# A change to a kernel

A Trainium2 kernel in raw Bass. Each change is traced through the code before it is run; then its result is given, and at the end why.

## The inputs

From the reference program:

~~~python
kernel_name = 'mk_early_fusion_d4_tok_img1024_r4_73052e'
~~~

The reference program's inputs, by name, type and shape:

~~~text
x: float32 [32, 3, 96, 96]
txt: float32 [32, 77, 256]
L0_tok_W: float32 [256, 768]
L0_tok_b: float32 [256]
L0_tok_cls_token: float32 [1, 1, 256]
L0_tok_pos_embedding: float32 [1, 37, 256]
L0_attn_Wq: float32 [256, 256]
L0_attn_Wk: float32 [256, 256]
L0_attn_Wv: float32 [256, 256]
L0_attn_Wp: float32 [256, 256]
L0_attn_bp: float32 [256]
L0_attn_Wr: float32 [16, 16, 128]
L0_attn_br: float32 [16, 128]
L0_ffn_gate_w: float32 [8, 256]
L0_ffn_gate_b: float32 [8]
L0_ffn_expert_bias: float32 [8]
L0_ffn_w1: float32 [8, 256, 1024]
L0_ffn_b1: float32 [8, 1024]
L0_ffn_w2: float32 [8, 1024, 256]
L0_ffn_b2: float32 [8, 256]
L1_attn_w_q: float32 [256, 256]
L1_attn_s_q: float32 []
L1_attn_b_q: float32 [256]
L1_attn_w_k: float32 [256, 256]
L1_attn_s_k: float32 []
L1_attn_b_k: float32 [256]
L1_attn_w_v: float32 [256, 256]
L1_attn_s_v: float32 []
L1_attn_b_v: float32 [256]
L1_attn_w_o: float32 [256, 256]
L1_attn_s_o: float32 []
L1_attn_b_o: float32 [256]
L1_ffn_attn_norm_w: float32 [256]
L1_ffn_ffn_norm_w: float32 [256]
L1_ffn_wq: float32 [256, 256]
L1_ffn_wk: float32 [64, 256]
L1_ffn_wv: float32 [64, 256]
L1_ffn_wo: float32 [256, 256]
L1_ffn_gate_w: float32 [8, 256]
L1_ffn_expert_w: float32 [8, 256, 256]
L2_attn_Wq: float32 [256, 256]
L2_attn_Wf: float32 [256, 256]
L2_attn_Wi: float32 [256, 256]
L2_attn_Wo: float32 [256, 256]
L2_ffn_w_gate: float32 [1024, 256]
L2_ffn_w_up: float32 [1024, 256]
L2_ffn_w_down: float32 [256, 1024]
L3_attn_Wq: float32 [256, 256]
L3_attn_Wk: float32 [256, 256]
L3_attn_Wv: float32 [256, 256]
L3_attn_Wo: float32 [256, 256]
L3_attn_lambda_q1: float32 [8]
L3_attn_lambda_k1: float32 [8]
L3_attn_lambda_q2: float32 [8]
L3_attn_lambda_k2: float32 [8]
L3_attn_subln_w: float32 [16]
L3_ffn_gate_w: float32 [8, 256]
L3_ffn_w1: float32 [8, 256, 256]
L3_ffn_w2: float32 [8, 256, 256]
~~~

## The kernel

This version passes the check below. Parts that the changes do not touch are left out, as marked.

~~~python
import math
from contextlib import ExitStack
import numpy as np
import concourse.bass as bass
# ... lines 5 to 10 stand in the diff
P = 128
NI = 96
PATCH = 16
NPATCH = (NI // PATCH) ** 2
CLS = 1 + NPATCH
NTXT = 77
T = CLS + NTXT
B = 32
D = 256
KD = D // P
G = 4
NG = B // G
N = G * T
H = 16
DH = D // H
E = 8
FF = 1024
KT = 3 * PATCH * PATCH // P
BANK = 512
ROUND = 1.5 * 2.0 ** 23
def flat(ap):
    return ap.rearrange("p a b -> p (a b)")
class Link:
    def __init__(self, eng, sem, i=0, per=0):
        self.eng, self.sem, self.base, self.per, self.n = eng, sem, i * per, per, 0
    def after(self, ins):
        ins.then_inc(self.sem, 1)
        self.n += 1
        self.eng.wait_ge(self.sem, self.base + self.n)
    def end(self):
        assert self.per in (0, self.n), (self.per, self.n)
class Core:
    def __init__(self, nc, stack):
        self.nc, self.in_use = nc, []
        self.resid = self.sb(stack, "resid", [P, B, D])
        self.moments = self.sb(stack, "moments", [P, B, 2])
        self.rstd = self.sb(stack, "rstd", [P, B])
        self.ident = self.sb(stack, "ident", [P, P])
        self.ones = self.sb(stack, "ones", [P, P])
    def sb(self, stack, name, shape, dt=F32):
        return stack.enter_context(self.nc.sbuf_tensor(name, shape, dt))
    def banks(self, stack, name, n, dt=F32):
        return stack.enter_context(self.nc.psum_tensor(name, [P, n, BANK], dt))
    def sems(self, names, phase):
        made = [self.nc.alloc_semaphore(f"{phase}_{n}") for n in names.split()]
        self.in_use += made
        return made
# ... lines 58 to 69 left out
def stats(eng, link, six, tiles):
    eng.memset(six[0:1, 0, 8:9], 0.0)
    for n, (src, _) in enumerate(tiles):
        last = eng.bn_stats(six[:T, n, 0:6], src)
# ... lines 74 to 76 left out
        last = eng.bn_aggr(six[:T, n, 6:8], six[:T, n, 0:6])
    link.after(last)
    eng.memset(six[0:1, 0, 8:9], 0.0)
    for n, (_, dst) in enumerate(tiles):
        last = eng.tensor_copy(dst, six[:T, n, 6:8])
    return last
def constants(c):
    (zero, made) = c.sems("zero made", "const")
    with c.nc.Block() as block:
        @block.vector
        def _(dve):
            dve.memset(c.ones[:], 1.0)
        @block.gpsimd
        def _(pool):
            pool.memset(c.ident[:], 0.0).then_inc(zero, 1)
            pool.wait_ge(zero, 1)
            pool.affine_select(out=c.ident[:], in_=c.ident[:], compare_op=ALU.not_equal, fill=1.0,
                               base=0, pattern=[[-1, P]], channel_multiplier=1).then_inc(made, 1)
            pool.wait_ge(made, 1)
def inverse_deviation(c, eps, ph):
    added, rooted, inverted = c.sems("added rooted inverted", ph + "_rstd")
    with c.nc.Block() as block:
        @block.vector
        def _(dve):
            dve.tensor_scalar(c.rstd[:T, :], c.moments[:T, :, 1], eps, None, ALU.add).then_inc(added, 1)
            dve.wait_ge(rooted, 1)
            dve.reciprocal(c.rstd[:T, :], c.rstd[:T, :]).then_inc(inverted, 1)
            dve.wait_ge(inverted, 1)
        @block.scalar
        def _(act):
            act.wait_ge(added, 1)
            act.activation(c.rstd[:T, :], c.rstd[:T, :], ACT.Sqrt).then_inc(rooted, 1)
def tokens(c, a):
    nc = c.nc
    with ExitStack() as st:
        patches = c.sb(st, "patches", [P, 2, KT, G, CLS])
        weight = c.sb(st, "tok_w", [P, KT, D])
        base = c.sb(st, "tok_base", [P, D])
        first = c.sb(st, "tok_first", [P, D])
        six = c.sb(st, "tok_six", [P, G, 9])
        acc = c.banks(st, "tok_acc", 4)
        (text_in, fixed_in, cls_in, patch_in0, patch_in1, summed, based, acc_free, link_s) = c.sems(
# ... lines 119 to 122 left out
            def _(sp):
                sp.dma_start(weight[:], a["tok_w"]).then_inc(fixed_in, 16)
                sp.dma_start(base[:CLS, :], a["tok_pos"]).then_inc(fixed_in, 16)
                sp.dma_start(first[:CLS, :], row(a["tok_b"], CLS)).then_inc(fixed_in, 16)
                sp.wait_ge(fixed_in, 48)
                sp.dma_start(first[0:1, :], a["tok_cls"]).then_inc(cls_in, 16)
                with sp.Fori(0, NG // 2) as i:
                    for u in range(2):
                        sp.wait_ge(summed, 2 * i + u + 1)
                        sp.dma_start(patches[:, u], a["patches"][bass.ds(2 * i + u, 1)].rearrange(
                            "a p k g c -> p (a k) g c")).then_inc(patch_in[u], 16)
            @block.scalar
            def _(act):
                act.dma_start(c.resid[CLS:T, :, :], a["txt"]).then_inc(text_in, 16)
# ... lines 137 to 176 left out
        def _(sp):
            sp.dma_start(out.rearrange("b t d -> t b d"), c.resid[:T, :, :]).then_inc(stored, 16)
            sp.wait_ge(stored, 16)
def normalize(dve, c, z, g, scale=None):
    for j in range(G):
        b = G * g + j
        last = dve.tensor_scalar(z[:T, j, :], c.tile(b), c.mean(b),
                                 c.scale(b) if scale is None else scale[:T, bass.ds(b, 1)],
                                 ALU.subtract, ALU.mult)
    return last
# ... lines 187 to 197 left out
def token_product(pe, out, xt, weight, bias=None, ones=None):
# ... lines 199 to 206 left out
def add_to_residual(dve, c, y, g):
    for j in range(G):
        b = G * g + j
        last = dve.tensor_tensor(c.tile(b), y[:T, j // 2, j % 2 * D:(j % 2 + 1) * D], c.tile(b), ALU.add)
    return last
def tile_stats(dve, c, link, six, g):
    return stats(dve, link, six, [(c.tile(G * g + j), flat(c.moments[:T, bass.ds(G * g + j, 1), :]))
# ... lines 214 to 219 left out
def random_feature_attention(c, a):
    nc = c.nc
    inverse_deviation(c, 1e-5, "rff")
    with ExitStack() as st:
# ... lines 224 to 231 left out
        zt = c.sb(st, "rff_zt", [P, KD, N])
# ... lines 233 to 245 left out
        six = c.sb(st, "rff_six", [P, G, 9])
# ... lines 247 to 255 left out
        with nc.Block() as block:
            @block.sync
            def _(sp):
                for w, name in ((wq, "rff_wq"), (wk, "rff_wk"), (wv, "rff_wv"), (wp, "rff_wp"),
                                (br, "rff_br"), (bp, "rff_bp")):
                    sp.dma_start(w[:], a[name]).then_inc(w_in, 16)
                sp.wait_ge(cleared, 1)
                for s in range(P // DH):
                    sp.dma_start(wr[DH * s:DH * (s + 1), s:H:P // DH, :], a["rff_wr"][:, s:H:P // DH, :])\
                      .then_inc(wr_in, 16)
            @block.tensor
            def _(pe):
# ... lines 268 to 271 left out
                with pe.Fori(0, NG) as g:
# ... lines 273 to 321 left out
                    token_product(pe, pp[:, 0:2], ot, wp, bp, c.ones).then_inc(y_sum, 1)
            @block.scalar
            def _(act):
                act.sem_inc(waves_ready, 2)
                act.wait_ge(fixed, 1)
                with act.Fori(0, NG) as g:
                    act.wait_ge(zt_sum, g + 1)
                    act.activation(zt[:], pg[:, :, :N], ACT.Copy).then_inc(zt_ready, 1)
# ... lines 330 to 345 left out
            def _(dve):
                dve.memset(wr[:], 0.0).then_inc(cleared, 1)
# ... lines 348 to 350 left out
                dve.wait_ge(w_in, 96)
# ... lines 352 to 359 left out
                dve.sem_inc(done, 1)
                dve.sem_inc(pair_ready, 2)
                with dve.Fori(0, NG) as g:
                    link = Link(dve, link_s, g, H + 5)
                    normalize(dve, c, z, g).then_inc(z_ready, 1)
# ... lines 365 to 377 left out
                    for h in range(H):
# ... lines 379 to 381 left out
                        link.after(dve.tensor_scalar(rounded[:, h % 2], angle, br[:, h:h + 1], ROUND,
                                                     ALU.add, ALU.add))
                        last = dve.scalar_tensor_tensor(less[:, h % 2], rounded[:, h % 2], ROUND, angle,
                                                        ALU.subtract, ALU.subtract)
                        last.then_inc(less_ready, 1)
                        if h % 4 == 2 and h >= 6:
                            keep_mix(h // 4 - 1)
                        if h >= 1:
                            keep_pair(h - 1)
                    keep_pair(H - 1)
                    keep_mix(H // 4 - 1)
                    dve.wait_ge(mix_ready, 4 * g + 4)
                    link.after(dve.tensor_scalar(inverse[:T], mixed[:T, :, :, DH], 1e-6 * RFF, None, ALU.add))
                    link.after(dve.reciprocal(inverse[:T], inverse[:T]))
                    dve.tensor_tensor(o[:T].rearrange("p j (h d) -> p h j d", h=H), mixed[:T, :, :, 0:DH],
                                      inverse[:T].unsqueeze(3).to_broadcast([T, H, G, DH]), ALU.mult)\
                       .then_inc(o_ready, 1)
                    dve.wait_ge(y_sum, g + 1)
                    link.after(add_to_residual(dve, c, pp[:, 0:2], g))
# ... lines 401 to 409 stand in the diff
    with ExitStack() as st:
        wg = c.sb(st, r.ph + "_wg", [P, KD, E])
        extra = c.sb(st, r.ph + "_extra", [P, 2, E])
        norm = c.sb(st, r.ph + "_norm", [P, KD])
        z = c.sb(st, r.ph + "_z", [P, 2, G, D])
        zt = c.sb(st, r.ph + "_zt", [P, 2, KD, N])
        pt = c.banks(st, r.ph + "_pt", 4)
        pl = c.banks(st, r.ph + "_pl", 2)
        (w_in, z_ready, zt_sum, zt_ready, copied, logits_sum, logits_ready, link_s) = c.sems(
            "w_in z_ready zt_sum zt_ready copied logits_sum logits_ready link", r.ph + "_gather")
        names = [w_gate] + list(gate_biases) + ([w_norm] if w_norm else [])
        with nc.Block() as block:
            @block.sync
            def _(sp):
                sp.dma_start(wg[:], a[w_gate]).then_inc(w_in, 16)
                for n, name in enumerate(gate_biases):
                    sp.dma_start(extra[:T, n, :], row(a[name], T)).then_inc(w_in, 16)
                if w_norm:
                    sp.dma_start(norm[:], a[w_norm]).then_inc(w_in, 16)
            @block.tensor
            def _(pe):
                pe.sem_inc(zt_sum, 2)
                pe.sem_inc(logits_sum, 2)
                pe.wait_ge(w_in, 16 * len(names))
                with pe.Fori(0, NG // 2) as i:
                    for u in range(2):
                        n = 2 * i + u
                        pe.wait_ge(z_ready, n + 1)
                        pe.wait_ge(zt_ready, n + 1)
                        to_features(pe, c, pt[:, 2 * u:2 * u + 2], z[:, u]).then_inc(zt_sum, 1)
                        pe.wait_ge(zt_ready, n + 3)
                        pe.wait_ge(logits_ready, n + 1)
                        for j in range(G):
                            for k in range(KD):
                                last = pe.matmul(pl[:T, u, j * E:(j + 1) * E], zt[:, u, k, j * T:(j + 1) * T],
                                                 wg[:, k, :], start=k == 0, stop=k == KD - 1)
                        last.then_inc(logits_sum, 1)
            @block.scalar
            def _(act):
                act.sem_inc(zt_ready, 2)
                act.wait_ge(w_in, 16 * len(names))
                with act.Fori(0, NG // 2) as i:
                    for u in range(2):
# ... lines 453 to 459 stand in the diff
                        last.then_inc(zt_ready, 1)
            @block.gpsimd
            def _(pool):
                pool.sem_inc(copied, 2)
# ... lines 464 to 471 stand in the diff
                dve.wait_ge(w_in, 16 * len(names))
                link = Link(dve, link_s)
                def logits(n, u):
                    dve.wait_ge(logits_sum, n + 3)
                    dst = r.share[:T, bass.ds(G * n, G), :]
                    src = pl[:T, u, :G * E].rearrange("p (j e) -> p j e", j=G)
                    bias = [extra[:T, m:m + 1, :].to_broadcast([T, G, E]) for m in range(len(gate_biases))]
                    if bias:
                        dve.tensor_tensor(dst, src, bias[0], ALU.add).then_inc(logits_ready, 1)
                        dve.wait_ge(logits_ready, n + 3)
                        for m in bias[1:]:
                            dve.tensor_tensor(dst, dst, m, ALU.add)
                    else:
                        dve.tensor_scalar(dst, src, 0.0, None, ALU.add).then_inc(logits_ready, 1)
# ... lines 486 to 491 stand in the diff
def ranks(dve, link, r, above, tie, before, rank):
    mine = r.share[:T].unsqueeze(3).to_broadcast([T, B, E, E])
    other = r.share[:T].unsqueeze(2).to_broadcast([T, B, E, E])
    dve.tensor_tensor(above[:T], other, mine, ALU.is_gt)
    link.after(dve.tensor_tensor(tie[:T], other, mine, ALU.is_equal))
    link.after(dve.tensor_tensor(tie[:T], tie[:T],
                                 before[:T].unsqueeze(1).to_broadcast([T, B, E, E]), ALU.mult))
    link.after(dve.tensor_tensor(above[:T], above[:T], tie[:T], ALU.add))
    link.after(dve.tensor_reduce(rank[:T], above[:T], AX.X, ALU.add))
def lower_index(pool, made, before):
    pool.memset(before[:], 1.0).then_inc(made, 1)
# ... lines 503 to 561 stand in the diff
    flat_share = r.share[:T].rearrange("p b e -> p (b e)")
    with ExitStack() as st:
        w1 = c.sb(st, r.ph + "_w1", [P, 2, KD, nf * P])
        w2 = c.sb(st, r.ph + "_w2", [P, 2, nf, D])
        b1 = c.sb(st, r.ph + "_b1", [P, 2, nf])
        loads = 3 if bias else 2
        inner = c.sb(st, r.ph + "_inner", [P, 2, nf, N])
        ph = c.banks(st, r.ph + "_ph", 4)
        py = c.banks(st, r.ph + "_py", 4)
        (w_in0, w_in1, inner_sum, inner_ready, y_sum, added) = c.sems(
            "w_in0 w_in1 inner_sum inner_ready y_sum added", r.ph + "_experts")
        w_in = (w_in0, w_in1)
        with nc.Block() as block:
            @block.sync
            def _(sp):
                with sp.Fori(0, E // 2) as i:
                    for v in range(2):
                        sp.wait_ge(y_sum, NG * (2 * i + v + 1))
                        sp.dma_start(w1[:, v], a[w1n][bass.ds(2 * i + v, 1)].rearrange(
                            "a p k f -> p (a k) f")).then_inc(w_in[v], 16)
                        if bias:
                            sp.dma_start(b1[:, v], a[bias][bass.ds(2 * i + v, 1)].rearrange(
                                "a p f -> p (a f)")).then_inc(w_in[v], 16)
                        sp.dma_start(w2[:, v], a[w2n][bass.ds(2 * i + v, 1)].rearrange(
                            "a p k f -> p (a k) f")).then_inc(w_in[v], 16)
            @block.tensor
            def _(pe):
                pe.sem_inc(y_sum, 2 * NG)
                with pe.Fori(0, E // 2) as i:
                    for v in range(2):
                        with pe.Fori(0, NG // 2) as q:
                            for u in range(2):
                                n = NG * (2 * i + v) + 2 * q + u
                                if u == 0:
                                    pe.wait_ge(w_in[v], 16 * loads * (i + 1))
                                for f in range(nf):
                                    bank = (nf * u + f) % 4
                                    pe.wait_ge(inner_ready, nf * n + f + 1)
                                    for k in range(KD):
                                        last = pe.matmul(ph[:, bank, :N], w1[:, v, k, f * P:(f + 1) * P],
                                                         r.zt[:, k, bass.ds(N * (2 * q + u), N)],
                                                         start=k == 0, stop=k == KD - 1)
                                    last.then_inc(inner_sum, 1)
                                pe.wait_ge(added, n + 1)
                                for j in range(G):
                                    for f in range(nf):
                                        if j == 0:
                                            pe.wait_ge(inner_ready, nf * n + f + 5)
# ... lines 610 to 612 left out
                                last.then_inc(y_sum, 1)
            @block.scalar
            def _(act):
                act.sem_inc(inner_ready, 4)
                with act.Fori(0, E // 2) as i:
                    for v in range(2):
                        with act.Fori(0, NG // 2) as q:
                            for u in range(2):
                                n = NG * (2 * i + v) + 2 * q + u
                                if bias and u == 0:
                                    act.wait_ge(w_in[v], 16 * loads * (i + 1))
                                act.wait_ge(y_sum, 2 * NG + n - 1)
                                for f in range(nf):
                                    act.wait_ge(inner_sum, nf * n + f + 1)
                                    act.activation(inner[:, u, f, :], ph[:, (nf * u + f) % 4, :N], func,
                                                   bias=b1[:, v, f:f + 1] if bias else 0.0).then_inc(inner_ready, 1)
            @block.vector
            def _(dve):
                dve.sem_inc(added, 2)
                with dve.Fori(0, E // 2) as i:
                    for v in range(2):
                        with dve.Fori(0, NG // 2) as q:
                            for u in range(2):
                                n = NG * (2 * i + v) + 2 * q + u
                                dve.wait_ge(y_sum, 2 * NG + n + 1)
                                dve.wait_ge(added, n + 2)
                                for j in range(G):
                                    b = G * (2 * q + u) + j
                                    last = dve.scalar_tensor_tensor(
                                        c.tile(b), py[:T, 2 * u + j // 2, j % 2 * D:(j % 2 + 1) * D],
                                        flat_share[:, bass.ds(E * b + 2 * i + v, 1)], c.tile(b),
                                        ALU.mult, ALU.add)
                                last.then_inc(added, 1)
def all_stats(c, ph):
    with ExitStack() as st:
        six = c.sb(st, ph + "_six", [P, G, 9])
        link_s, done = c.sems("link done", ph + "_stats")
        with c.nc.Block() as block:
            @block.vector
            def _(dve):
                dve.sem_inc(done, 1)
                with dve.Fori(0, NG) as g:
                    link = Link(dve, link_s, g, 2)
                    dve.wait_ge(done, g + 1)
                    tile_stats(dve, c, link, six, g).then_inc(done, 1)
                    link.end()
# ... lines 659 to 670 stand in the diff
        self.ph, self.dm, self.kv, self.scale, self.causal = ph, dm, kv, scale, causal
        self.affine, self.norm, self.differential, self.keep = affine, norm, differential, keep
NX = 16
LAMBDA_INIT = 0.8 - 0.6 * math.exp(-0.3 * 12)
LARGEST = float(np.finfo(np.float32).max)
def softmax_attention(c, a, s):
    nc = c.nc
    ph, dm = s.ph, s.dm
    maps = D // dm
    nr = G * maps // NX
    nh = P // dm
    share = maps // H
    with ExitStack() as st:
# ... lines 684 to 697 left out
        scale2 = c.sb(st, ph + "_scale2", [P, B])
        z = c.sb(st, ph + "_z", [P, G, D])
        zt = c.sb(st, ph + "_zt", [P, KD, N])
# ... lines 701 to 706 left out
        pt = c.sb(st, ph + "_pt", [P, 2, NX, T])
# ... lines 708 to 713 left out
        six = c.sb(st, ph + "_six", [P, G, 9])
# ... lines 715 to 717 left out
        (w_in, own_made, fixed, prep_s, lam_sum, lam_exp, z_ready, zt_sum, zt_ready, qk_sum, qk_ready, v_sum,
         v_ready, masked, score_sum, less_ready, exp_ready, turned, kept, mix_sum, mix_ready, square_ready,
         root_ready, o_ready, ot_sum, ot_ready, y_sum, done, link_s) = c.sems(
# ... lines 721 to 738 left out
        with nc.Block() as block:
            @block.sync
            def _(sp):
                for dst, src in loads:
                    sp.dma_start(dst, src).then_inc(w_in, 16)
            @block.gpsimd
            def _(pool):
                pool.memset(own[:], 1.0).then_inc(own_made, 1)
                pool.memset(future[:], 0.0).then_inc(own_made, 1)
                pool.tensor_copy(identh[:], c.ident[:]).then_inc(own_made, 1)
                pool.wait_ge(own_made, 3)
                pool.affine_select(out=own[:], in_=own[:], compare_op=ALU.is_ge, fill=0.0, base=0,
                                   pattern=[[-dm, nh]], channel_multiplier=1).then_inc(own_made, 1)
                pool.affine_select(out=future[:], in_=future[:], compare_op=ALU.is_ge, fill=-1e30, base=0,
                                   pattern=[[0, 4], [-1, T]], channel_multiplier=1).then_inc(own_made, 1)
                pool.wait_ge(own_made, 5)
                pool.affine_select(out=own[:], in_=own[:], compare_op=ALU.is_ge, fill=0.0, base=dm - 1,
                                   pattern=[[dm, nh]], channel_multiplier=-1).then_inc(own_made, 1)
# ... lines 757 to 769 left out
            def _(pe):
                pe.sem_inc(score_sum, 2)
                pe.sem_inc(mix_sum, 2)
                pe.wait_ge(w_in, 16 * len(loads))
                pe.wait_ge(own_made, 6)
                with pe.Fori(0, NG) as g:
                    pe.wait_ge(z_ready, g + 1)
# ... lines 777 to 801 left out
                    def turn(n, q):
# ... lines 803 to 840 left out
            def _(act):
# ... lines 842 to 848 left out
                with act.Fori(0, NG) as g:
# ... lines 850 to 855 left out
                    for n, dst in enumerate((qt, kt)):
                        for m in range(KD):
                            if s.affine:
                                last = act.activation(dst[:, m, :], ps[:, 2 * n + m, :N], ACT.Identity,
                                                      bias=fore[:, n, m:m + 1], scale=factors[:, n:n + 1])
# ... lines 861 to 1005 left out
def weigh_two(c, r):
    with ExitStack() as st:
        above, tie = (c.sb(st, f"two_{n}", [P, B, E, E]) for n in ("above", "tie"))
        rank, taken = (c.sb(st, f"two_{n}", [P, B, E]) for n in ("rank", "taken"))
        before = c.sb(st, "two_before", [P, E, E])
        most, total = (c.sb(st, f"two_{n}", [P, B]) for n in ("most", "total"))
        made, link_s, less_ready, exp_ready = c.sems("made link less_ready exp_ready", "two")
        with c.nc.Block() as block:
            @block.gpsimd
            def _(pool):
                lower_index(pool, made, before)
            @block.scalar
            def _(act):
                act.wait_ge(less_ready, 1)
                act.activation(r.share[:T], r.share[:T], ACT.Exp).then_inc(exp_ready, 1)
# ... lines 1021 to 1035 left out
def linear_experts(c, r, a, name):
# ... lines 1037 to 1039 left out
    with ExitStack() as st:
        w = c.sb(st, r.ph + "_w", [P, KD, E * D])
        py = c.banks(st, r.ph + "_py", 8)
        w_in, y_sum, added = c.sems("w_in y_sum added", r.ph + "_experts")
        with nc.Block() as block:
            @block.sync
            def _(sp):
                sp.dma_start(w[:], a[name]).then_inc(w_in, 16)
            @block.tensor
            def _(pe):
                pe.wait_ge(w_in, 16)
                with pe.Fori(0, E) as e:
                    for n in range(pairs):
                        pe.wait_ge(added, pairs * e + n + 1)
                        for j in range(2):
                            b = 2 * n + j
                            for k in range(KD):
                                last = pe.matmul(py[:T, n % 8, j * D:(j + 1) * D], r.zt[:, k, b * T:(b + 1) * T],
                                                 w[:, k, bass.ds(D * e, D)], start=k == 0, stop=k == KD - 1)
                        last.then_inc(y_sum, 1)
# ... lines 1060 to 1072 left out
def grouped_block(c, a):
    inverse_deviation(c, 1e-5, "gqa")
    with ExitStack() as st:
        inner = c.sb(st, "gqa_inner", [P, B, D])
# ... lines 1077 to 1080 left out
            def _(dve):
                dve.tensor_tensor(c.rstd[:T, :], c.moments[:T, :, 0], c.moments[:T, :, 0], ALU.mult).then_inc(squared, 1)
                dve.wait_ge(squared, 1)
                dve.tensor_tensor(c.moments[:T, :, 1], c.moments[:T, :, 1], c.rstd[:T, :], ALU.add)\
                   .then_inc(squared, 1)
                dve.wait_ge(squared, 2)
# ... lines 1087 to 1102 left out
def route_by_threshold(c, r):
    nc = c.nc
    with ExitStack() as st:
        above, tie = (c.sb(st, f"cap_{n}", [P, B, E, E]) for n in ("above", "tie"))
        rank, value, at_least, equal = (c.sb(st, f"cap_{n}", [P, B, E]) for n in ("rank", "value", "at_least", "equal"))
        places, runs, totals = (c.sb(st, f"cap_{n}", [P, E, B]) for n in ("places", "runs", "totals"))
        before = c.sb(st, "cap_before", [P, E, E])
        earlier = c.sb(st, "cap_earlier", [P, P])
        most = c.sb(st, "cap_most", [P, B])
        count, level, step, trial, room = (c.sb(st, f"cap_{n}", [P, E]) for n in ("count", "level", "step", "trial", "room"))
        pc = c.banks(st, "cap_pc", 3)
        made, link_s, less_ready, exp_ready, counted, summed, counted2, summed2, marked, prefixed, scan_s = c.sems(
            "made link less_ready exp_ready counted summed counted2 summed2 marked prefixed scan", "cap")
# ... lines 1116 to 1120 left out
            def _(pool):
                lower_index(pool, made, before)
                pool.memset(earlier[:], 1.0).then_inc(made, 1)
                pool.wait_ge(made, 3)
                pool.affine_select(out=earlier[:], in_=earlier[:], compare_op=ALU.is_gt, fill=0.0, base=0,
                                   pattern=[[1, P]], channel_multiplier=-1).then_inc(made, 1)
            @block.scalar
            def _(act):
                act.wait_ge(less_ready, 1)
                act.activation(r.share[:T], r.share[:T], ACT.Exp).then_inc(exp_ready, 1)
            @block.tensor
            def _(pe):
                with pe.Fori(0, steps) as i:
                    pe.wait_ge(counted, i + 1)
                    pe.matmul(pc[:, 0, :E], c.ones[:T, :], count[:T, :], start=True, stop=True).then_inc(summed, 1)
                pe.wait_ge(counted2, 1)
                pe.matmul(pc[:, 0, :E], c.ones[:T, :], count[:T, :], start=True, stop=True).then_inc(summed2, 1)
                pe.wait_ge(made, 4)
                pe.wait_ge(marked, 1)
                marks = equal[:T].rearrange("p b e -> p (b e)")
                pe.matmul(pc[:T, 1, :B * E], earlier[:T, :T], marks, start=True, stop=True)
                pe.matmul(pc[:T, 2, :B * E], c.ones[:T, :T], marks, start=True, stop=True).then_inc(prefixed, 1)
# ... lines 1143 to 1218 left out
        zt = c.sb(st, "gla_zt", [P, KD, N])
        rows = c.sb(st, "gla_rows", [P, G, 2, D])
        high, total = (c.sb(st, f"gla_{n}", [P, G * 2]) for n in ("high", "total"))
        v = c.sb(st, "gla_v", [P, G, D])
        fall = c.sb(st, "gla_fall", [P, G, D])
        after = c.sb(st, "gla_after", [P, G, D])
# ... lines 1225 to 1232 left out
        six = c.sb(st, "gla_six", [P, G, 9])
# ... lines 1234 to 1245 left out
            def _(sp):
                for dst, name in ((wqf[:, :, :D], "gla_wq"), (wqf[:, :, D:], "gla_wf"), (wv[:], "gla_wv"),
                                  (wo[:], "gla_wo")):
                    sp.dma_start(dst, a[name]).then_inc(w_in, 16)
# ... lines 1250 to 1429 left out
        xt = c.sb(st, "bit_xt", [P, KD, N], BF16)
        size, grid, back, back2 = (c.sb(st, f"bit_{n}", [P, G]) for n in ("size", "grid", "back", "back2"))
        swish = c.sb(st, "bit_swish", [P, 2, FF])
        inner = c.sb(st, "bit_inner", [P, 2, FF])
# ... lines 1434 to 1436 left out
        six = c.sb(st, "bit_six", [P, G, 9])
# ... lines 1438 to 1440 left out
        py = c.banks(st, "bit_py", 2)
# ... lines 1442 to 1447 left out
            def _(sp):
                for n, name in enumerate(("bit_gate", "bit_up", "bit_down")):
                    sp.dma_start(w[:, n, :], a[name].rearrange("p k f -> p (k f)")).then_inc(w_in, 16)
# ... lines 1451 to 1474 left out
                    def turn(j):
                        pe.wait_ge(i_ready, G * g + j + 1)
                        pe.wait_ge(it_ready, G * g + j + 1)
                        for f in range(NF):
                            last = pe.transpose(pi[:, 0, f * P:f * P + T], ih[:T, j % 2, f * P:(f + 1) * P],
                                                identh[:T, :T])
                        last.then_inc(it_sum, 1)
# ... lines 1482 to 1645 left out
~~~

## The check

Each version is built for the chip and then run in the instruction-level simulator with its race detector on. The run must end, and the outputs must be finite and agree with the reference within bounds. A version can fail by a data race, a semaphore race, a deadlock, NaN or inf, wrong values, a read of memory that it has not written, or a refusal by the build. The simulator fills memory that was never written with NaN and refuses most reads of bytes that still belong to an earlier tile. The race detector takes semaphore waits and drains, with what follows from them, as order. Queue order serves between TensorE's matmuls and transposes, except in the row-tile case below; on another engine it does not order a compute instruction's write after an earlier compute instruction's read, whatever the distance. It also counts as data races, when nothing orders them, two engines on one PSUM bank and 32-partition quadrant, reads included; two matmuls from different row tiles of one tiling mode into one bank and quadrant; and two Pool instructions in which different Q7 cores both read or both write the same 16 partitions, the cores being counted from each operand's start partition. A wait on an engine's compute instruction covers its earlier compute instructions. Most reads of SBUF or PSUM bytes last written under another tensor's name are refused, padding included.

## Change 1, to the kernel above

~~~diff
--- before.py
+++ after.py
@@ -5,6 +5,7 @@
 from concourse import mybir
 F32 = mybir.dt.float32
 BF16 = mybir.dt.bfloat16
+I32 = mybir.dt.int32
 ALU = mybir.AluOpType
 ACT = mybir.ActivationFunctionType
 AX = mybir.AxisListType
@@ -401,9 +402,12 @@
                     tile_stats(dve, c, link, six, g).then_inc(done, 1)
                     link.end()
 class Routing:
-    def __init__(self, c, st, ph):
-        self.ph = ph
-        self.zt = c.sb(st, ph + "_zta", [P, KD, B * T])
+    def __init__(self, c, st, ph, rows=False):
+        self.ph, self.rows = ph, rows
+        if rows:
+            self.z = c.sb(st, ph + "_zr", [P, B, D])
+        else:
+            self.zt = c.sb(st, ph + "_zta", [P, KD, B * T])
         self.share = c.sb(st, ph + "_share", [P, B, E])
 def gather_tokens(c, r, z_of, w_gate, gate_biases, w_norm, a):
     nc = c.nc
@@ -453,7 +457,8 @@
                         n = 2 * i + u
                         act.wait_ge(zt_sum, n + 3)
                         act.wait_ge(logits_sum, n + 1)
-                        act.wait_ge(copied, n + 1)
+                        if not r.rows:
+                            act.wait_ge(copied, n + 1)
                         for k in range(KD):
                             last = act.activation(zt[:, u, k, :], pt[:, 2 * u + k, :N], ACT.Copy,
                                                   scale=norm[:, k:k + 1] if w_norm else 1.0)
@@ -464,8 +469,12 @@
                 with pool.Fori(0, NG // 2) as i:
                     for u in range(2):
                         n = 2 * i + u
-                        pool.wait_ge(zt_ready, n + 3)
-                        pool.tensor_copy(r.zt[:, :, bass.ds(N * n, N)], zt[:, u]).then_inc(copied, 1)
+                        if r.rows:
+                            pool.wait_ge(z_ready, n + 1)
+                            pool.tensor_copy(r.z[:T, bass.ds(G * n, G), :], z[:T, u]).then_inc(copied, 1)
+                        else:
+                            pool.wait_ge(zt_ready, n + 3)
+                            pool.tensor_copy(r.zt[:, :, bass.ds(N * n, N)], zt[:, u]).then_inc(copied, 1)
             @block.vector
             def _(dve):
                 dve.sem_inc(logits_ready, 2)
@@ -486,6 +495,8 @@
                 with dve.Fori(0, NG // 2) as i:
                     for u in range(2):
                         dve.wait_ge(zt_sum, 2 * i + u + 1)
+                        if r.rows:
+                            dve.wait_ge(copied, 2 * i + u + 1)
                         z_of(dve, z[:, u], 2 * i + u).then_inc(z_ready, 1)
                     for u in range(2):
                         logits(2 * i + u, u)
@@ -503,59 +514,235 @@
     pool.wait_ge(made, 1)
     pool.affine_select(out=before[:], in_=before[:], compare_op=ALU.is_gt, fill=0.0, base=0,
                        pattern=[[1, E], [-1, E]], channel_multiplier=0).then_inc(made, 1)
-def route_first(c, r, a):
-    nc = c.nc
+S = 256
+NS = S // P
+NB = (B * T + E * (S - 1)) // S
+SMALLEST = 0.5 - 0.5 / S
+class Dispatch:
+    def __init__(self, c, st, ph):
+        self.slot = c.sb(st, ph + "_slot", [P, B], I32)
+        self.expert = c.sb(st, ph + "_expert", [1, NB], I32)
+        self.x = c.nc.dram_tensor(ph + "_xd", (NB * S, D), F32, kind="Internal").ap()
+        self.y = c.nc.dram_tensor(ph + "_yd", (NB * S, D), F32, kind="Internal").ap()
+def route_first(c, r, d):
     with ExitStack() as st:
         above, tie = (c.sb(st, f"first_{n}", [P, B, E, E]) for n in ("above", "tie"))
-        rank = c.sb(st, "first_rank", [P, B, E])
+        rank, chosen, place = (c.sb(st, f"first_{n}", [P, B, E]) for n in ("rank", "chosen", "place"))
+        runs, totals, places = (c.sb(st, f"first_{n}", [P, E, B]) for n in ("runs", "totals", "places"))
         before = c.sb(st, "first_before", [P, E, E])
-        b2 = c.sb(st, "first_b2", [G * E, G, D])
-        chosen = c.sb(st, "first_chosen", [G * E, 2, T])
+        earlier = c.sb(st, "first_earlier", [P, P])
+        blocks, start, end, total = (c.sb(st, f"first_{n}", [P, E]) for n in ("blocks", "start", "end", "total"))
+        number = c.sb(st, "first_number", [1, NB], I32)
+        block_of = c.sb(st, "first_block_of", [1, NB])
+        passed = c.sb(st, "first_passed", [1, NB, E])
+        slot = c.sb(st, "first_slot", [P, B])
+        zero = c.sb(st, "first_zero", [P, D])
         pc = c.banks(st, "first_pc", 2)
-        py = c.banks(st, "first_py", 4)
-        (b2_in, cleared, made, link_s, shared, turned, kept, y_sum, added) = c.sems(
-            "b2_in cleared made link shared turned kept y_sum added", "first")
-        with nc.Block() as block:
+        (made, link_s, shared, prefixed, zero_made, cleared, slotted, sent) = c.sems(
+            "made link shared prefixed zero_made cleared slotted sent", "first")
+        with c.nc.Block() as block:
             @block.sync
             def _(sp):
-                sp.wait_ge(cleared, 1)
-                for j in range(G):
-                    sp.dma_start(b2[j * E:(j + 1) * E, j, :], a["top1_b2"]).then_inc(b2_in, 16)
+                sp.wait_ge(zero_made, 1)
+                sp.dma_start(d.x.rearrange("(p a) f -> p a f", p=P),
+                             zero[:].unsqueeze(1).to_broadcast([P, NB * NS, D])).then_inc(cleared, 16)
             @block.gpsimd
             def _(pool):
-                pool.memset(b2[:], 0.0).then_inc(cleared, 1)
+                pool.memset(zero[:], 0.0).then_inc(zero_made, 1)
                 lower_index(pool, made, before)
+                pool.memset(earlier[:], 1.0).then_inc(made, 1)
+                pool.wait_ge(made, 3)
+                pool.affine_select(out=earlier[:], in_=earlier[:], compare_op=ALU.is_gt, fill=0.0, base=0,
+                                   pattern=[[1, P]], channel_multiplier=-1).then_inc(made, 1)
+                pool.iota(number[:], [[1, NB]], base=0, channel_multiplier=0).then_inc(made, 1)
+                pool.wait_ge(cleared, 16)
+                pool.wait_ge(slotted, 1)
+                for b in range(B):
+                    pool.indirect_dma_start(d.x, bass.IndirectOffsetOnAxis(ap=d.slot[:T, b:b + 1], axis=0),
+                                            r.z[:T, b, :], None).then_inc(sent, 16)
+                pool.wait_ge(sent, 16 * B)
+            @block.tensor
+            def _(pe):
+                pe.wait_ge(made, 4)
+                pe.wait_ge(shared, 1)
+                marks = chosen[:T].rearrange("p b e -> p (b e)")
+                pe.matmul(pc[:T, 0, :B * E], earlier[:T, :T], marks, start=True, stop=True)
+                pe.matmul(pc[:T, 1, :B * E], c.ones[:T, :T], marks, start=True, stop=True).then_inc(prefixed, 1)
             @block.vector
             def _(dve):
                 link = Link(dve, link_s)
-                dve.wait_ge(made, 2)
+                dve.wait_ge(made, 5)
+                dve.memset(runs[:], 1.0)
+                link.after(dve.tensor_copy(block_of[:], number[:]))
                 ranks(dve, link, r, above, tie, before, rank)
-                dve.tensor_scalar(r.share[:T], rank[:T], 0.0, None, ALU.is_equal).then_inc(shared, 1)
-                for g in range(NG):
-                    dve.wait_ge(turned, g + 1)
-                    if g >= 2:
-                        dve.wait_ge(y_sum, g - 1)
-                    dve.tensor_copy(chosen[:, g % 2, :], pc[:G * E, g % 2, :T]).then_inc(kept, 1)
-                    dve.wait_ge(y_sum, g + 1)
-                    add_to_residual(dve, c, py[:, 2 * (g % 2):2 * (g % 2) + 2], g).then_inc(added, 1)
+                dve.memset(runs[:, :, 0:1], 0.0)
+                dve.tensor_scalar(chosen[:T], rank[:T], 0.0, None, ALU.is_equal).then_inc(shared, 1)
+                dve.wait_ge(prefixed, 1)
+                link.after(dve.tensor_copy(totals[:T], pc[:T, 1, :B * E].rearrange("p (b e) -> p e b", e=E)))
+                link.after(dve.tensor_tensor_scan(places[:T].rearrange("p e b -> p (e b)"),
+                                                  runs[:T].rearrange("p e b -> p (e b)"),
+                                                  totals[:T].rearrange("p e b -> p (e b)"), 0.0, ALU.mult, ALU.add))
+                dve.tensor_copy(total[:T, :], places[:T, :, B - 1])
+                link.after(dve.tensor_tensor(places[:T], places[:T], totals[:T], ALU.subtract))
+                link.after(dve.tensor_scalar(blocks[:T, :], total[:T, :], 1.0 / S, SMALLEST, ALU.mult, ALU.add))
+                link.after(dve.tensor_scalar(blocks[:T, :], blocks[:T, :], ROUND, None, ALU.add))
+                link.after(dve.tensor_scalar(blocks[:T, :], blocks[:T, :], ROUND, None, ALU.subtract))
+                link.after(dve.tensor_tensor(above[:T, 0], before[:T],
+                                             blocks[:T, :].unsqueeze(1).to_broadcast([T, E, E]), ALU.mult))
+                link.after(dve.tensor_reduce(start[:T, :], above[:T, 0], AX.X, ALU.add))
+                dve.tensor_tensor(end[:T, :], start[:T, :], blocks[:T, :], ALU.add)
+                link.after(dve.tensor_tensor(place[:T], places[:T].rearrange("p e b -> p b e"),
+                                             pc[:T, 0, :B * E].rearrange("p (b e) -> p b e", e=E), ALU.add))
+                link.after(dve.tensor_scalar(start[:T, :], start[:T, :], float(S), None, ALU.mult))
+                link.after(dve.tensor_tensor(place[:T], place[:T],
+                                             start[:T, :].unsqueeze(1).to_broadcast([T, B, E]), ALU.add))
+                link.after(dve.tensor_tensor(place[:T], place[:T], chosen[:T], ALU.mult))
+                link.after(dve.tensor_reduce(slot[:T, :], place[:T], AX.X, ALU.add))
+                dve.tensor_copy(d.slot[:T, :], slot[:T, :]).then_inc(slotted, 1)
+                link.after(dve.tensor_tensor(passed[:], block_of[:].unsqueeze(2).to_broadcast([1, NB, E]),
+                                             end[0:1, :].unsqueeze(1).to_broadcast([1, NB, E]), ALU.is_ge))
+                link.after(dve.tensor_reduce(block_of[:], passed[:], AX.X, ALU.add))
+                link.after(dve.tensor_scalar(block_of[:], block_of[:], float(E - 1), None, ALU.min))
+                dve.tensor_copy(d.expert[:], block_of[:])
+def expert_blocks(c, d, a):
+    nf = FF // P
+    with ExitStack() as st:
+        x = c.sb(st, "blocks_x", [P, 2, NS, D])
+        xt = c.sb(st, "blocks_xt", [P, 2, KD, S])
+        w1 = c.sb(st, "blocks_w1", [P, 2, KD, FF])
+        w2 = c.sb(st, "blocks_w2", [P, 2, nf, D])
+        b1 = c.sb(st, "blocks_b1", [P, 2, nf])
+        b2 = c.sb(st, "blocks_b2", [P, 2, D])
+        inner = c.sb(st, "blocks_inner", [P, 2, nf, S])
+        y = c.sb(st, "blocks_y", [P, 2, NS, D])
+        pt = c.banks(st, "blocks_pt", 2)
+        ph = c.banks(st, "blocks_ph", 4)
+        py = c.banks(st, "blocks_py", 2)
+        (x_in0, x_in1, w_in0, w_in1, turned, xt_ready, inner_sum, inner_ready, y_sum, y_ready, y_out0,
+         y_out1) = c.sems("x_in0 x_in1 w_in0 w_in1 turned xt_ready inner_sum inner_ready y_sum y_ready "
+                          "y_out0 y_out1", "top1_blocks")
+        x_in, w_in, y_out = (x_in0, x_in1), (w_in0, w_in1), (y_out0, y_out1)
+        x_blocks, y_blocks = (t.rearrange("(k s p) f -> k p s f", s=NS, p=P) for t in (d.x, d.y))
+        with c.nc.Block() as block:
+            @block.sync
+            def _(sp):
+                with sp.Fori(0, NB // 2) as i:
+                    for u in range(2):
+                        k = 2 * i + u
+                        sp.wait_ge(turned, k + 1)
+                        sp.dma_start(x[:, u], x_blocks[bass.ds(k, 1)].rearrange(
+                            "a p s f -> p (a s) f")).then_inc(x_in[u], 16)
+                        e = sp.value_load(d.expert[0:1, bass.ds(k, 1)], min_val=0, max_val=E - 1)
+                        sp.wait_ge(y_ready, k + 1)
+                        sp.dma_start(w1[:, u], a["top1_w1"][bass.ds(e, 1)].rearrange(
+                            "a p k f -> p (a k) f")).then_inc(w_in[u], 16)
+                        sp.dma_start(b1[:, u], a["top1_b1"][bass.ds(e, 1)].rearrange(
+                            "a p f -> p (a f)")).then_inc(w_in[u], 16)
+                        sp.dma_start(w2[:, u], a["top1_w2"][bass.ds(e, 1)].rearrange(
+                            "a p k f -> p (a k) f")).then_inc(w_in[u], 16)
+                        sp.dma_start(b2[:, u], a["top1_b2"][bass.ds(e, 1)].to_broadcast([P, D])).then_inc(
+                            w_in[u], 16)
             @block.tensor
             def _(pe):
-                pe.wait_ge(shared, 1)
-                pe.wait_ge(b2_in, 16 * G)
+                pe.sem_inc(turned, 2)
+                def turn(k, u, i):
+                    pe.wait_ge(x_in[u], 16 * (i + 1))
+                    pe.wait_ge(xt_ready, k + 1)
+                    for m in range(KD):
+                        for s in range(NS):
+                            last = pe.transpose(pt[:, u, m * S + s * P:m * S + (s + 1) * P],
+                                                x[:, u, s, m * P:(m + 1) * P], c.ident[:])
+                    last.then_inc(turned, 1)
+                with pe.Fori(0, NB // 2) as i:
+                    for u in range(2):
+                        k = 2 * i + u
+                        turn(k, u, i)
+                        pe.wait_ge(xt_ready, k + 3)
+                        pe.wait_ge(w_in[u], 64 * (i + 1))
+                        for f in range(nf):
+                            if f % 2 == 0:
+                                pe.wait_ge(inner_ready, nf // 2 * k + f // 2 + 1)
+                            for m in range(KD):
+                                last = pe.matmul(ph[:, f // 2, f % 2 * S:(f % 2 + 1) * S],
+                                                 w1[:, u, m, f * P:(f + 1) * P], xt[:, u, m, :],
+                                                 start=m == 0, stop=m == KD - 1)
+                            if f % 2 == 1:
+                                last.then_inc(inner_sum, 1)
+                        pe.wait_ge(y_ready, k + 1)
+                        for s in range(NS):
+                            for f in range(nf):
+                                if s == 0 and f % 2 == 0:
+                                    pe.wait_ge(inner_ready, nf // 2 * k + f // 2 + 5)
+                                last = pe.matmul(py[:, u, s * D:(s + 1) * D],
+                                                 inner[:, u, f, s * P:(s + 1) * P], w2[:, u, f, :],
+                                                 start=f == 0, stop=f == nf - 1)
+                        last.then_inc(y_sum, 1)
+            @block.scalar
+            def _(act):
+                act.sem_inc(inner_ready, 4)
+                with act.Fori(0, NB // 2) as i:
+                    for u in range(2):
+                        k = 2 * i + u
+                        act.wait_ge(w_in[u], 64 * (i + 1))
+                        act.wait_ge(y_ready, k + 1)
+                        for f in range(0, nf, 2):
+                            act.wait_ge(inner_sum, nf // 2 * k + f // 2 + 1)
+                            act.activation(inner[:, u, f, :], ph[:, f // 2, :S], ACT.Relu, bias=b1[:, u, f:f + 1])
+                            act.activation(inner[:, u, f + 1, :], ph[:, f // 2, S:], ACT.Relu,
+                                           bias=b1[:, u, f + 1:f + 2]).then_inc(inner_ready, 1)
+            @block.vector
+            def _(dve):
+                dve.sem_inc(xt_ready, 2)
+                dve.sem_inc(y_ready, 2)
+                dve.sem_inc(y_out0, 16)
+                dve.sem_inc(y_out1, 16)
+                with dve.Fori(0, NB // 2) as i:
+                    for u in range(2):
+                        k = 2 * i + u
+                        dve.wait_ge(turned, k + 3)
+                        dve.tensor_scalar(xt[:, u].rearrange("p m t -> p (m t)"), pt[:, u, :], 0.0, None,
+                                          ALU.add).then_inc(xt_ready, 1)
+                        dve.wait_ge(y_sum, k + 1)
+                        dve.wait_ge(y_out[u], 16 * (i + 1))
+                        for s in range(NS):
+                            last = dve.tensor_tensor(y[:, u, s, :], py[:, u, s * D:(s + 1) * D], b2[:, u], ALU.add)
+                        last.then_inc(y_ready, 1)
+            @block.gpsimd
+            def _(pool):
+                with pool.Fori(0, NB // 2) as i:
+                    for u in range(2):
+                        k = 2 * i + u
+                        pool.wait_ge(y_ready, k + 3)
+                        pool.dma_start(y_blocks[bass.ds(k, 1)].rearrange("a p s f -> p (a s) f"),
+                                       y[:, u]).then_inc(y_out[u], 16)
+                for u in range(2):
+                    pool.wait_ge(y_out[u], 16 * (NB // 2 + 1))
+def collect_rows(c, d, ph):
+    with ExitStack() as st:
+        y = c.sb(st, ph + "_row", [P, 2, G, D])
+        six = c.sb(st, ph + "_rsix", [P, G, 9])
+        fetched0, fetched1, link_s, done = c.sems("fetched0 fetched1 link done", ph + "_collect")
+        fetched = (fetched0, fetched1)
+        with c.nc.Block() as block:
+            @block.gpsimd
+            def _(pool):
                 for g in range(NG):
                     if g >= 2:
-                        pe.wait_ge(kept, g - 1)
-                    pe.transpose(pc[:G * E, g % 2, :T],
-                                 r.share[:T, G * g:G * (g + 1), :].rearrange("p j e -> p (j e)"),
-                                 c.ident[:T, :T]).then_inc(turned, 1)
-                    pe.wait_ge(kept, g + 1)
-                    if g >= 2:
-                        pe.wait_ge(added, g - 1)
-                    for m in range(2):
-                        last = pe.matmul(py[:T, 2 * (g % 2) + m, :], chosen[:, g % 2, :],
-                                         b2[:, 2 * m:2 * m + 2, :].rearrange("p j d -> p (j d)"),
-                                         start=True, stop=True)
-                    last.then_inc(y_sum, 1)
+                        pool.wait_ge(done, g - 1)
+                    for j in range(G):
+                        pool.indirect_dma_start(y[:T, g % 2, j, :], None, d.y, bass.IndirectOffsetOnAxis(
+                            ap=d.slot[:T, G * g + j:G * g + j + 1], axis=0)).then_inc(fetched[g % 2], 16)
+            @block.vector
+            def _(dve):
+                link = Link(dve, link_s)
+                for g in range(NG):
+                    if g >= 1:
+                        dve.wait_ge(done, g)
+                    dve.wait_ge(fetched[g % 2], 16 * G * (g // 2 + 1))
+                    tiles = c.resid[:T, G * g:G * (g + 1), :]
+                    link.after(dve.tensor_tensor(tiles, y[:T, g % 2], tiles, ALU.add))
+                    stats(dve, link, six, [(c.resid[:T, G * g + j, :], c.moments[:T, G * g + j, :])
+                                           for j in range(G)]).then_inc(done, 1)
 def experts(c, r, a, names, nf, func, bias):
     nc = c.nc
     w1n, w2n = names
@@ -659,12 +846,14 @@
 def top1_experts(c, a):
     inverse_deviation(c, 1e-5, "top1")
     with ExitStack() as st:
-        r = Routing(c, st, "top1")
-        gather_tokens(c, r, lambda dve, z, g: normalize(dve, c, z, g), "top1_wg",
-                      ("top1_gate_b", "top1_expert_bias"), None, a)
-        route_first(c, r, a)
-        experts(c, r, a, ("top1_w1", "top1_w2"), FF // P, ACT.Relu, "top1_b1")
-    all_stats(c, "top1")
+        d = Dispatch(c, st, "top1")
+        with ExitStack() as st2:
+            r = Routing(c, st2, "top1", rows=True)
+            gather_tokens(c, r, lambda dve, z, g: normalize(dve, c, z, g), "top1_wg",
+                          ("top1_gate_b", "top1_expert_bias"), None, a)
+            route_first(c, r, d)
+        expert_blocks(c, d, a)
+        collect_rows(c, d, "top1")
 class Attention:
     def __init__(self, ph, dm=DH, kv=H, scale=DH ** -0.5, causal=False, affine=False, norm=None,
                  differential=False, keep=None):
~~~

### Trace

1. The diff in order.
   - `I32` is added.
   - `Routing` gets `rows`: `r.z` [P,32,256] replaces `r.zt`.
   - In `gather_tokens`, ACT drops its `copied` wait when `rows` is set. Pool copies `z[:T, u]` on `z_ready`, and DVE waits on `copied` before it rewrites z.
   - New constants S, NS, NB, SMALLEST; `Dispatch` holds an I32 slot table, an expert table, and DRAM tensors x and y.
   - `route_first` is rewritten: a counting sort (PE into `pc` banks 0 and 1, DVE arithmetic), a DMA that zeroes d.x, and 32 indirect scatters.
   - `expert_blocks` is new, with 8 PSUM banks and twelve semaphores.
   - `collect_rows` is new: gathers, residual add, stats.
   - `top1_experts` calls these in place of `experts` and `all_stats`.

2. Sizes. CLS = 37, T = 114, B*T = 3648. NB = (3648 + 2040)//256 = 22, which is even, so `Fori(0, NB // 2)` makes 11 trips of two. d.x has 5632 rows = 128 * 44, and NB*NS = 44 matches the zeroing DMA. In `expert_blocks` PSUM is 2 + 4 + 2 = 8 banks. SBUF there is about 62 KiB plus about 34 KiB persistent, far below the roughly 208 KiB usable.

3. `gather_tokens` with rows. `copied` starts at 2. DVE at n = 0 and 1 waits for 1 and 2; at n = 2 it waits for 3, which is Pool's copy of n = 0 out of the same z half. Is z protected from PE too? `zt_sum` n+1 still stands. Is zt protected without `copied`? Its only remaining reader is the logits matmul, covered by `act.wait_ge(logits_sum, n + 1)`. Closed.

4. Pool constants in `route_first`. `made` counts: before memset 1, before select 2, earlier memset 3, earlier select 4, iota 5. `pool.wait_ge(made, 3)` needs all three previous increments. PE's wait for 4 is met by the earlier select, since iota is later on the same engine. DVE waits for 5 before it reads `number` and `before`. Closed. The zero DMA waits on `zero_made`, and the scatters wait on `cleared` 16 and on `slotted`.

5. DVE up to the matmul. `dve.memset(runs[:], 1.0)` is followed by a linked copy into `block_of`. `ranks` ends linked. Then `runs[:, :, 0:1]` is set to 0 and `chosen` increments `shared`. PE waits for `shared`, writes both banks and increments `prefixed`; DVE waits for it. The wait on `chosen` covers the earlier memset, so `runs` is ready for the scan. Bank use is ordered: DVE reads pc only after `prefixed`. Closed.

6. DVE after the matmul. `totals` is copied and linked. The scan computes runs*state + totals into `places` and is linked. The next two lines are:
   `dve.tensor_copy(total[:T, :], places[:T, :, B - 1])`
   `link.after(dve.tensor_tensor(places[:T], places[:T], totals[:T], ALU.subtract))`
   The copy reads column 31 of every expert in `places`, on partitions 0 to 113. The subtraction writes all of `places`, those columns included. Is there a wait between the two? The link wait before them follows the scan, so it orders neither. The copy has no `link.after` and no increment. The link wait on the subtraction comes after the write has been issued.
   So the write follows an earlier unsynchronised read of the same bytes on VectorE. By the check's statement, queue order on an engine other than TensorE does not order a write after an earlier read. The Trainium skill, on VectorE's DRAIN, describes a start-to-start gap and not a data fence, and gives the semaphore as one of the remedies for a same-engine hazard. That page's measurements are of read-after-write, so the verdict here rests on the detector's rule. No second engine's wait sits between the lines to supply order. Finding: a data race on `first_places`, bytes of b = 31.

7. Other in-place steps nearby. `blocks` is updated three times, each linked. `above[:T, 0]` is rewritten after the linked rank reduction. `end` reads `start` without a link, but the next instruction, the `place` addition, is linked. Its wait covers the `end` addition before `start` is scaled in place. So that case closes where step 6 does not. `passed` reads `block_of` and is linked before the reduction writes it. `d.slot` is a new destination, read only behind `slotted`.

8. Arithmetic. total = 256 gives 1 + 0.498, rounded to 1. 257 gives 1.502, rounded to 2. 0 gives 0. `before[e, e']` is 1 where e > e', so `start` is the exclusive prefix of blocks. Each token has exactly one rank 0 because ties break by index, so slots are unique. The Trainium skill's DMA page requires indices unique within one scatter; they are also distinct across the 32. The sum of blocks is at most 22, so rows stay below 5632. Idle blocks are clamped to expert 7 and contain zero rows. Values are right when the order holds.

9. `expert_blocks`. At k = 0, `turned` = 2 admits the x load and `y_ready` = 2 admits the weights. At k = 2, `turned` ≥ 3 means block 0 was transposed, and `y_ready` ≥ 3 means block 0 is finished. The four weight loads give 64 per trip per half, matching `64 * (i + 1)`. `inner_ready` starts at 4: the first bank's wait is 4k + 1, and the last wait before the second matmuls is 4k + 3 + 5 - 1 = 4k + 7 at f // 2 = 3.
   Correction: f // 2 + 5 at 3 is 8, so the wait is 4k + 8, which is all four pairs of block k on top of the initial 4.
   ACT reads a ph bank only after both halves are written. `pt`, `py` and `xt` are reused behind `xt_ready`, `y_ready` and `y_sum`. `y_out` starts at 16 and ends at 192 = 16 * 12, which Pool awaits. At k = 21 the last y wait is 16 * 11, met by the store of k = 19. No cycle appears.

10. `collect_rows`. Each half takes four gathers, 64 per use, and DVE waits for 64 * (g // 2 + 1). Pool's reuse at g waits for `done` g - 1, which is group g - 2. The residual sum is linked before stats, and `done` g orders `six` for the next group. d.y is fully written by 22 block stores before it is read. Closed.

11. Weighing. No build refusal, hang or unwritten read follows from the printed lines. The fault of step 6 is unconditional straight-line code: the unlinked copy of `places[:T, :, B - 1]` beside the in-place subtraction. It is met on every schedule, before any later stage. The forecast is that the race detector reports `places` as a write after read on VectorE.

Verdict before the run: it fails with a data race (chance of passing: 6 in 100).

### Result

The version failed with a data race.

~~~text
RaceCondition: Single-core race (core 0)
WRITE(first_places) without proper synchronization with prior op READ(first_places) which is DVE instruction #869, but this WRITE is only synchronized with DVE instructions through #868.
Prior Instruction I-1897 : DVE TensorCopy wait:S[first_link]>=7 out=[dt.float32@first_total_set:[[8, 114], [1, 8]]] in=[dt.float32@first_places_set+31:[[256, 114], [32, 8]]] 
Current Instruction I-1898 : DVE TensorTensor out=[dt.float32@first_places_set:[[256, 114], [1, 256]]] in=[dt.float32@first_places_set:[[256, 114], [1, 256]], dt.float32@first_totals_set:[[256, 114], [1, 256]]] op=AluOpType.subtract  update:S[first_link]++1
~~~

## Trying a fix

Step 6 found it. I-1897 is the copy into `total` at `first_places_set+31`, and I-1898 is the subtraction in place. The subtraction is synchronized only through DVE #868, the copy being #869. The repair must make the copy itself complete before the subtraction issues.

~~~diff
--- before.py
+++ after.py
@@ -583,5 +583,5 @@
                                                   runs[:T].rearrange("p e b -> p (e b)"),
                                                   totals[:T].rearrange("p e b -> p (e b)"), 0.0, ALU.mult, ALU.add))
-                dve.tensor_copy(total[:T, :], places[:T, :, B - 1])
+                link.after(dve.tensor_copy(total[:T, :], places[:T, :, B - 1]))
                 link.after(dve.tensor_tensor(places[:T], places[:T], totals[:T], ALU.subtract))
                 link.after(dve.tensor_scalar(blocks[:T, :], total[:T, :], 1.0 / S, SMALLEST, ALU.mult, ALU.add))
~~~

The link now increments on the copy and DVE waits for that count, so the read of column 31 ends before `places` is rewritten. This `Link` has `per` 0 and counts as it goes, so no total changes. The unlinked `end` and `d.slot` lines are each covered by a later link before their sources change. The risk left lies in parts not yet reached: 32 scatters in flight into `d.x`, the register-indexed weight loads, and the final gathers. Chance of passing: 70 in 100.

The patched version stopped with an error in the simulator.

~~~text
RuntimeError: Attempt to update semaphore #129 top1_blocks_y_out0 in software dma but it must start at 0 and instead its value is 16
~~~

### A second try, on top of the first

The first cause was right: the race on `first_places` is gone, and a fault it hid now shows. The message says a software DMA was to update semaphore #129, `top1_blocks_y_out0`, which must start at 0 and holds 16. In `expert_blocks` the stores of `y` come from `pool.dma_start` and add 16 to `y_out[u]`, but `dve.sem_inc(y_out0, 16)` has run before the first one. Step 9 took that head start for harmless. `y_out1` has the same line. A repair must leave both at 0 until the first store and lower every wait by 16: DVE at trip i needs i earlier stores of that half, so 16 * i, and Pool needs NB // 2 = 11, so 176. `sent`, `fetched0` and `fetched1` get no such increment.

~~~diff
--- before.py
+++ after.py
@@ -695,6 +695,4 @@
                 dve.sem_inc(xt_ready, 2)
                 dve.sem_inc(y_ready, 2)
-                dve.sem_inc(y_out0, 16)
-                dve.sem_inc(y_out1, 16)
                 with dve.Fori(0, NB // 2) as i:
                     for u in range(2):
@@ -704,5 +702,5 @@
                                           ALU.add).then_inc(xt_ready, 1)
                         dve.wait_ge(y_sum, k + 1)
-                        dve.wait_ge(y_out[u], 16 * (i + 1))
+                        dve.wait_ge(y_out[u], 16 * i)
                         for s in range(NS):
                             last = dve.tensor_tensor(y[:, u, s, :], py[:, u, s * D:(s + 1) * D], b2[:, u], ALU.add)
@@ -717,5 +715,5 @@
                                        y[:, u]).then_inc(y_out[u], 16)
                 for u in range(2):
-                    pool.wait_ge(y_out[u], 16 * (NB // 2 + 1))
+                    pool.wait_ge(y_out[u], 16 * (NB // 2))
 def collect_rows(c, d, ph):
     with ExitStack() as st:
~~~

Both semaphores are 0 at their first store. At i = 0 the DVE wait asks for 0 and passes; later it asks for exactly the stores already issued from that half, and the next store there follows `y_ready`, hence that wait. Pool's final 176 equals 11 stores of 16. New risks are a wait for 0 held in a loop register, and the gathers of `collect_rows`, which the message gives no sign of having run. Chance of passing: 80 in 100.

The patched version passed the check.

The pass confirms both patches together: the link around the `total` copy supplies the missing order, and the three `y_out` edits let the semaphores start at 0 while each wait still covers the same stores. The `y_out` edits were not run without the link. Nothing of the change is given up; one completion wait on VectorE is added. The check reports no further place; the patched version was not run on a chip.

## Why change 1 failed

The check's rule decides the race: queue order on an engine other than TensorE does not order a write after an earlier read. `places` is new in `route_first`, so no earlier wait protected the pair.

The second fault falls under the Trainium skill's DMA page, which says that a DMA semaphore must be 0 at its first DMA use; the message applies this to a software DMA, one issued by `pool`. `y_out` is new too.

Harm from the race on a chip is not settled.

The trace in hindsight. Step 6 decided the first verdict, with the right pair and the right column, b = 31. Step 9's "5 - 1 = 4k + 7" is a slip that the same step corrects: 4k + 3 + 5 is 4k + 8.

Step 9 also passed `y_out` on its counts, 16 at the start and 192 at the end, without asking what value the semaphore may hold at its first DMA. The counts were consistent, but the starting value was not allowed, and so step 11's forecast named only one of the two faults. The first try's forecast listed its remaining risks without this one as well.

The patched version's pass bears out, in the simulator, the orderings accepted in steps 3, 4, 5, 7 and 10, and its outputs agree with the reference, as the arithmetic of step 8 requires.

To carry over. A `link.after` around the writing instruction itself waits only after that write is issued, which is too late. When a semaphore gets a head start, check whether a software DMA (one issued by `pool`) increments it: its value must be 0 at the first such DMA, so leave out the head start, for example by lowering the waits.
